# DLRM-style recommendation tower: embedding gathers, pairwise interactions, layer norms and MLP

A Trainium2 kernel in raw Bass, and a series of changes to it. Each change is traced through the code, then its result is given.

The kernel processes 512 samples in four groups of 128. The gpsimd queue gathers embedding rows, the tensor engine transposes, projects and forms the pairwise products in PSUM banks, and the scalar and vector engines copy, normalise and restack the results in SBUF. A software pipeline over `END` ticks fixes the program order of the tensor, scalar and vector engines, and a written-out tail finishes the last groups. For the last group, banks from earlier stages are reused: `f_bank` returns `PY[0]`, and `layer1`, `layer2` and `layer3` return `TU`, `PC`, `PF` and `PZ`. All ordering between engines, and much of that between dependent instructions of one engine, comes from counting semaphores that are never reset.

## The inputs

The reference program's inputs, by name, type and shape:

~~~text
r_dense_t: float32 [512, 256]
ids: int32 [512, 26]
tbl_0: float32 [1250, 64]
tbl_1: float32 [12500, 64]
tbl_2: float32 [12500, 64]
tbl_3: float32 [1250, 64]
tbl_4: float32 [12500, 64]
tbl_5: float32 [1250, 64]
tbl_6: float32 [1250, 64]
tbl_7: float32 [1000, 64]
tbl_8: float32 [1250, 64]
tbl_9: float32 [1250, 64]
tbl_10: float32 [1000, 64]
tbl_11: float32 [1250, 64]
tbl_12: float32 [1250, 64]
tbl_13: float32 [1000, 64]
tbl_14: float32 [1000, 64]
tbl_15: float32 [125000, 64]
tbl_16: float32 [125000, 64]
tbl_17: float32 [1000, 64]
tbl_18: float32 [12500, 64]
tbl_19: float32 [1250, 64]
tbl_20: float32 [1250, 64]
tbl_21: float32 [1000, 64]
tbl_22: float32 [125000, 64]
tbl_23: float32 [12500, 64]
tbl_24: float32 [12500, 64]
tbl_25: float32 [1000, 64]
W_top1: float32 [768, 512]
b_top1: float32 [512]
W_top2: float32 [512, 256]
b_top2: float32 [256]
W_top3: float32 [256, 1]
L0_rec_Wd: float32 [128, 256]
L0_rec_gd: float32 [128]
L0_rec_bd: float32 [128]
L0_rec_Ws: float32 [128, 64]
L0_rec_gs: float32 [128]
L0_rec_bs: float32 [128]
L0_rec_Wsi: float32 [32, 26]
L0_rec_gsi: float32 [32]
L0_rec_bsi: float32 [32]
L0_rec_Wl: float32 [512, 528]
L0_rec_gl: float32 [512]
L0_rec_bl: float32 [512]
~~~

## The kernel

This version passes the check below. Parts that the changes do not touch are left out, as marked.

~~~python
from contextlib import ExitStack
import numpy as np
import concourse.bass as bass
from concourse import mybir
ALU = mybir.AluOpType
ACT = mybir.ActivationFunctionType
AX_X = mybir.AxisListType.X
F32 = mybir.dt.float32
BF16 = mybir.dt.bfloat16
I32 = mybir.dt.int32
P = 128
EPS = 1e-5
B = 512
NF = 26
D = 64
E = 128
PR = 32
DENSE = 256
OUT = 512
KEPT = 384
H1 = 512
H2 = 256
GROUP = 128
NG = B // GROUP
TILES = GROUP * NF // P
PAIRS = TILES // 2
HALF = TILES // 2
QS = 16
QUARTERS = GROUP // QS
BLOCKS = QUARTERS // 2
QUAD = 4 * D
ITEMS = 2 * PR + 3
SLOTS = QS // 4
NB = GROUP // 4
KC = PR // 8
ROW_ONE, ROW_S, ROW_XS = 32, 64, 96
ROWS_X = ROW_XS + 1
def span(k):
    return P * k // NF, (P * k + P - 1) // NF
SPANS = [span(k)[1] - span(k)[0] + 1 for k in range(HALF)]
AT = [sum(SPANS[:k]) for k in range(HALF)]
NSPAN = sum(SPANS)
def pieces(k):
    lo, hi = span(k)
    out = []
    for c in range(BLOCKS):
        a, b = max(lo, QS * c), min(hi, QS * c + QS - 1)
        if a <= b:
            out.append((c, (a - QS * c) * PR, (b - a + 1) * PR, (AT[k] + a - lo) * PR))
    return out
LAST_PAIR = [(QS * NF * (c + 1) - 1) // P for c in range(BLOCKS)]
FIRST_PAIR = [QS * NF * c // P for c in range(BLOCKS)]
STEPS = NG * PAIRS
QUADS = STEPS // 2
QUADS_AHEAD = 3
TICKS = 4
END = 130
def pairs_at(tick, lag, n=STEPS):
    k, rest = divmod(tick - lag, TICKS)
    return [k] if rest == 0 and 0 <= k < n else []
def quads_at(tick, lag):
    return [k // 2 for k in pairs_at(tick, lag) if k % 2 == 0]
def blocks_at(tick, lag):
    return [BLOCKS * (k // PAIRS) + c for k in pairs_at(tick, lag) for c in range(BLOCKS) if LAST_PAIR[c] == k % PAIRS]
def groups_at(tick, lag, n=NG):
    return [g for g in range(n) if TICKS * PAIRS * (g + 1) + lag == tick]
def gram_entry(p, k):
    i, c = p % PR, KC * (p // PR) + k
    return None if i == c else (i, c) if i > c else (PR - 1 - i, PR - 1 - c)
STACKING = 16 * 2 * 4
COPIED = 2 * 4
ACT_PARTS = [(1, 1), (1, 2), (1, 3), (3, 2), (3, 3)]
POOL_PARTS = [(2, 0), (2, 1), (2, 2), (2, 3)]
DVE_PARTS = [(a, r) for a in range(4) for r in range(4) if (a, r) not in ACT_PARTS + POOL_PARTS]
EARLY = NB // 2
NTU, NPC = 2, 2
def wait_if_any(eng, semaphore, value):
    if value > 0:
        eng.wait_ge(semaphore, value)
def dlrm_tower(nc, t):
    ctx = ExitStack()
    with ctx:
        def sb(name, shape, dt=F32):
            return ctx.enter_context(nc.sbuf_tensor(name, shape, dt))
        def pb(name, shape):
            return ctx.enter_context(nc.psum_tensor(name, shape, F32))
        def sem(name):
            return ctx.enter_context(nc.semaphore(name))
# ... lines 89 to 103 left out
        T = sb("T", [P, GROUP // 2, ITEMS])
# ... lines 105 to 169 left out
        TU = [pb(f"tu{i}", [P, 512]) for i in range(NTU)]
        PC = [pb(f"pc{i}", [P, QS, PR]) for i in range(NPC)]
        PY = [pb(f"py{i}", [P, QS, PR]) for i in range(2)]
        PZ = pb("pz", [P, 512])
        PZv = PZ[:, 0:SLOTS * ITEMS].rearrange("p (b c) -> p c b", c=ITEMS)
        PF = pb("pf", [P, 512])
# ... lines 176 to 191 left out
        f_done = sem("f_done")
        tz_done = sem("tz_done")
        m1_done = sem("m1_done")
        m2_done = sem("m2_done")
        m3_done = sem("m3_done")
        x_done = sem("x_done")
# ... lines 198 to 201 left out
        w5_done = sem("w5_done")
        embT_ready = sem("embT_ready")
        wc_ready = sem("wc_ready")
        mbd_ready = sem("mbd_ready")
        u_sd_ready = sem("u_sd_ready")
        cs_ready = sem("cs_ready")
        ysq_ready = sem("ysq_ready")
        y_sd_ready = sem("y_sd_ready")
        xcol_ready = sem("xcol_ready")
        gram_ready = sem("gram_ready")
        f_sd_ready = sem("f_sd_ready")
        zT_ready = sem("zT_ready")
        h1_ready = sem("h1_ready")
        h2_ready = sem("h2_ready")
        y_ready = sem("y_ready")
        x_ms_ready = sem("x_ms_ready")
        xT_ready = sem("xT_ready")
        x_sd_ready = sem("x_sd_ready")
        xs_ready = sem("xs_ready")
        zx_xs_ready = sem("zx_xs_ready")
        wl5_ready = sem("wl5_ready")
        dve_setup = sem("dve_setup")
        wsT_ready = sem("wsT_ready")
        wbd_ready = sem("wbd_ready")
        wsi_ready = sem("wsi_ready")
# ... lines 227 to 251 left out
        stored = sem("stored")
        def f_bank(g):
            return PF if g < NG - 1 else PY[0][:, :, :].rearrange("p b c -> p (b c)")
        def folded(g, a, r, columns):
            at = PR * (a % 2) + KC * r
            of = gram[PR * a:PR * a + PR, g % 2, at:at + KC, columns]
            row, k, column = of.ap
            return bass.AP(of.tensor, of.offset, [row, (NB * (PR - KC - 2 * KC * r), 2), k, column])
        def layer1(g, m):
            return PF[:, P * m:P * m + P] if g < NG - 1 else [*TU, *(c[:, :, :].rearrange("p b c -> p (b c)") for c in PC)][m][:, 0:P]
        def layer2(g, m):
            return PF[:, P * m:P * m + P] if g < NG - 1 else [PF, PZ][m][:, 0:P]
        def layer3(g):
            return PF[0:1, 0:GROUP] if g < NG - 1 else TU[0][0:1, 0:GROUP]
        block = ctx.enter_context(nc.Block())
        @block.sync
        def _(sp):
            sp.dma_start(index_parts[:, :], t["index_parts"]).then_inc(l_ids, 16)
            sp.dma_start(proj_w[:, :], t["proj_w"]).then_inc(l_proj, 16)
            sp.dma_start(bias9[:, 0:E], t["bs"].partition_broadcast(P)).then_inc(l_nine, 16)
            sp.dma_start(sel9[:, :, :], t["sel9"]).then_inc(l_nine, 16)
            sp.wait_ge(gathered[0], 32)
            for dst, src in ((wl, "wl"), (wlx, "wlx"), (gb, "gb"), (sel, "sel"), (gbsi, "gbsi"), (mask, "mask"),
                             (glbl, "glbl"), (w1, "w1"), (b1, "b1"), (w2, "w2"), (b2, "b2"), (w3, "w3")):
                sp.dma_start(dst[tuple(slice(None) for _ in dst.shape)], t[src]).then_inc(l_late, 16)
            def stack(g, samples):
                sp.wait_ge(gram_ready, g * QUARTERS + samples.stop // SLOTS)
                wait_if_any(sp, f_done, g - 1)
                for a in range(2):
                    for r in range(4):
                        sp.dma_start(z[g % 2][PR * r:PR * r + PR, :, a, :, samples], folded(g, a, r, samples)).then_inc(stacked[g % 2], 16)
            for g in range(NG - 1):
                stack(g, slice(0, NB))
            sp.wait_ge(y_ready, NG)
            sp.dma_start(t["out"].rearrange("b one -> one b"), y_row[:, :]).then_inc(stored, 16)
            sp.wait_ge(stored, 16)
        @block.gpsimd
        def _(pool):
            pool.memset(eps[:, :], EPS).then_inc(consts_ready, 1)
            pool.memset(ones[:, :], 1.0).then_inc(consts_ready, 1)
            pool.memset(mbd[:, :], 0.0).then_inc(consts_ready, 1)
            pool.wait_ge(l_ids, 16)
            def gather(pairs):
                for pair in pairs:
                    g, j = divmod(pair, PAIRS)
                    if pair % 2 == 0:
                        wait_if_any(pool, t_done, pair // 2 + 1 - QUADS_AHEAD)
                    for half in range(2):
                        pool.indirect_dma_start(
                            emb[:, 2 * pair + half, :], None, t["tables"],
                            bass.IndirectOffsetOnAxis(ap=rows_at[:, 2 * g + half, j:j + 1], axis=0),
                        ).then_inc(gathered[pair], 16)
            pool.tensor_tensor(rows_at[:, :, :], ids.rearrange("p (h k) -> p h k", k=HALF),
                               bases.unsqueeze(1).to_broadcast([P, NG * TILES // HALF, HALF]),
                               ALU.add).then_inc(rows_ready, 1)
            pool.wait_ge(rows_ready, 1)
            gather(range(6))
            pool.memset(T[:, :, ITEMS - 1:ITEMS], 1.0).then_inc(consts_ready, 1)
            pool.memset(fold[:, :, :], 0.0).then_inc(consts_ready, 1)
            pool.memset(foldx[:, :], 0.0).then_inc(consts_ready, 1)
            for i in range(2):
                pool.memset(zx[i][:, :, :], 0.0).then_inc(consts_ready, 1)
            pool.wait_ge(consts_ready, 8)
            for i in range(2):
                pool.memset(zx[i][ROW_ONE:ROW_ONE + 1, :, :], 1.0).then_inc(consts_ready, 1)
            gather(range(6, STEPS))
            last = NG - 1
            pool.wait_ge(gram_ready, NG * QUARTERS - QUARTERS // 2)
            pool.wait_ge(f_done, last - 1)
            for a in range(4):
                for r in range(4):
                    pool.tensor_copy(z[last % 2][PR * r:PR * r + PR, :, a, :, 0:EARLY], folded(last, a, r, slice(0, EARLY)))
            pool.wait_ge(gram_ready, NG * QUARTERS)
            for a, r in POOL_PARTS:
                i = pool.tensor_copy(z[last % 2][PR * r:PR * r + PR, :, a, :, EARLY:], folded(last, a, r, slice(EARLY, NB)))
            i.then_inc(late_stacked, 1)
        @block.tensor
        def _(pe):
            def transposes(i):
                for half in range(2):
                    pe.wait_ge(gathered[2 * i + half], 32)
                    if half == 0:
                        wait_if_any(pe, multiplied, i + 1 - NTU)
                    mm = pe.transpose(TU[i % NTU][:, P * half:P * half + P],
                                      emb[:, 4 * i + 2 * half:4 * i + 2 * half + 2, :].rearrange("p t d -> p (t d)"), ident)
                mm.then_inc(t_done, 1)
            def spread_products(i):
                pe.wait_ge(embT_ready, i + 1)
                for half in range(2):
                    mm = pe.matmul(TU[i % NTU][:, QUAD + P * half:QUAD + P * half + P],
                                   embT[:, i % 2, P * half:P * half + P], mbd[:, :], start=True, stop=True)
                mm.then_inc(v_done, 1)
            def combine(step):
                g, j = divmod(step, PAIRS)
# ... lines 346 to 349 left out
                for c, col, n, at in pieces(j):
# ... lines 351 to 357 left out
                    if j == LAST_PAIR[c]:
                        mm.then_inc(c_done, 1)
            def project(m):
                pe.wait_ge(cs_ready, m + 1)
# ... lines 362 to 370 left out
                for half in range(2):
                    at = slice(D * half, D * half + D)
                    mm = pe.matmul(PY[half][:, :, :].rearrange("p b c -> p (b c)"), wg[at, :],
                                   cs[at, m % 2, :, :].rearrange("p b c -> p (b c)"),
                                   start=False, stop=True, skip_group_check=True)
                mm.then_inc(y_done, 1)
            def gram_products(m, half):
                pe.wait_ge(T_ready, 2 * m + half + 1)
# ... lines 379 to 382 left out
                for b in range(SLOTS):
                    for h in range(2):
                        of = T[:, at + 2 * b + h, :]
                        mm = pe.matmul(PZ[2 * PR * h:2 * PR * h + 2 * PR, ITEMS * b:ITEMS * (b + 1)],
                                       of[:, 0:2 * PR], of, start=True, stop=True)
                mm.then_inc(z_done, 1)
            def flat_layer(g, k):
                if k == 0:
# ... lines 391 to 395 left out
                        pe.wait_ge(wl5_ready, 1)
                        pe.wait_ge(wl_ready, KC)
                if k < KC:
                    pe.matmul(f_bank(g)[:, :], zm[g % 2][:, k, :, :].rearrange("p a b -> p (a b)"), wl[:, k, :],
                              start=(k == 0), stop=False)
                else:
                    pe.wait_ge(linear_ready, g + 1)
                    pe.matmul(f_bank(g)[:, :], zx[g % 2][0:ROWS_X, :, :].rearrange("p a b -> p (a b)"), wl5[0:ROWS_X, :],
                              start=False, stop=True).then_inc(f_done, 1)
            def z_transposes(g):
                pe.wait_ge(znorm_ready, g + 1)
                for c in range(KEPT // P):
                    mm = pe.transpose(f_bank(g)[:, P * c:P * c + P], znorm[:, P * c:P * c + P], ident)
                mm.then_inc(tz_done, 1)
            def mlp1(g, m):
                pe.wait_ge(zT_ready, g + 1)
                for c in (3, 4, 0, 1, 2):
                    rhs = zT[:, c, :] if c < 3 else denseT[:, c - 3, GROUP * g:GROUP * (g + 1)]
                    mm = pe.matmul(layer1(g, m), w1[:, c, P * m:P * m + P], rhs, start=(c == 3), stop=(c == 2))
                mm.then_inc(m1_done, 1)
            def mlp1_dense(g, m):
                for c in (3, 4):
                    pe.matmul(layer1(g, m), w1[:, c, P * m:P * m + P], denseT[:, c - 3, GROUP * g:GROUP * (g + 1)],
                              start=(c == 3), stop=False)
            def mlp1_rest(g, m):
                pe.wait_ge(zT_ready, g + 1)
                for c in range(3):
                    mm = pe.matmul(layer1(g, m), w1[:, c, P * m:P * m + P], zT[:, c, :], start=False, stop=(c == 2))
                mm.then_inc(m1_done, 1)
            def mlp2(g):
                if g < NG - 1:
                    pe.wait_ge(h1_ready, (g + 1) * (H1 // P))
                    for m in range(H2 // P):
                        for c in range(H1 // P):
                            mm = pe.matmul(layer2(g, m), w2[:, c, P * m:P * m + P], h1[:, c, :],
                                           start=(c == 0), stop=(c == H1 // P - 1))
                else:
                    pe.wait_ge(y_ready, g)
                    for c in range(H1 // P):
                        pe.wait_ge(h1_ready, g * (H1 // P) + c + 1)
                        for m in range(H2 // P):
                            mm = pe.matmul(layer2(g, m), w2[:, c, P * m:P * m + P], h1[:, c, :],
                                           start=(c == 0), stop=(c == H1 // P - 1))
                mm.then_inc(m2_done, 1)
            def mlp3(g):
                pe.wait_ge(h2_ready, g + 1)
                for c in range(H2 // P):
                    mm = pe.matmul(layer3(g), w3[:, c:c + 1], h2[:, c, :],
                                   start=(c == 0), stop=(c == H2 // P - 1))
                mm.then_inc(m3_done, 1)
            def bias_sums():
                pe.wait_ge(consts_ready, 2)
                pe.wait_ge(wsi_ready, 1)
                pe.matmul(PZ[:, 0:PR], ones[0:NF, :], wsi_rows[0:NF, 0, :], start=True, stop=True).then_inc(sc_done, 1)
            def spread_matrix():
                pe.wait_ge(l_proj, 16)
                pe.wait_ge(wsT_ready, 1)
                pe.transpose(TU[1][:, 0:P], wsT, ident).then_inc(wc_done, 1)
                pe.wait_ge(wc_ready, 1)
                pe.matmul(TU[1][:, P:2 * P], wc[:, :], wc[:, :], start=True, stop=True).then_inc(m_done, 1)
            def x_projected():
                pe.wait_ge(wd_ready, 1)
                pe.wait_ge(l_dense, 32)
                for g in range(NG):
                    for c in range(DENSE // P):
                        mm = pe.matmul(PF[:, E * g:E * g + E], denseT[:, c, GROUP * g:GROUP * (g + 1)], wdT[:, c, :],
                                       start=(c == 0), stop=(c == DENSE // P - 1))
                mm.then_inc(x_done, 1)
            def x_transposes():
                pe.wait_ge(x_rows_ready, 1)
                for g in range(NG):
                    mm = pe.transpose(PF[:, GROUP * g:GROUP * (g + 1)], x_rows[:, g, :], ident)
                mm.then_inc(xt_done, 1)
            def x_sums():
                pe.wait_ge(xT_ready, 1)
                pe.matmul(PF[0:1, :], ones[:, 0:1], xT[:, :], start=True, stop=True).then_inc(xs_done, 1)
            def folded_weights():
                pe.wait_ge(fold_ready, 1)
                pe.wait_ge(xs_ready, 1)
                for k in range(KC):
                    pe.matmul(PF[0:ROWS_X, :], fold[:, k, :], wl[:, k, :], start=(k == 0), stop=False)
                pe.matmul(PF[0:ROWS_X, :], foldx[:, :], wlx[:, :], start=False, stop=True).then_inc(w5_done, 1)
            spread_matrix()
            bias_sums()
            x_projected()
            x_transposes()
            transposes(0)
            spread_products(0)
            transposes(1)
            spread_products(1)
            for tick in range(END):
                for m in blocks_at(tick, 19):
                    gram_products(m, 1)
                for step in pairs_at(tick, 0):
                    combine(step)
                for g in groups_at(tick, 36, NG - 3):
                    flat_layer(g, 2)
                for g in groups_at(tick, 75, NG - 3):
                    mlp2(g)
# ... lines 495 to 603 left out
            mlp1_dense(last, 1)
            gram_products(end, 1)
            mlp1(last - 1, 1)
            mlp1_dense(last, 2)
            mlp1(last - 1, 2)
            mlp1(last - 1, 3)
            for k in range(5):
                flat_layer(last, k)
            mlp2(last - 1)
            z_transposes(last)
            mlp1_dense(last, 3)
            mlp3(last - 1)
            for k in range(4):
                mlp1_rest(last, k)
            mlp2(last)
            mlp3(last)
        @block.scalar
        def _(act):
            act.dma_start(comb_w[:, :], t["comb_w"]).then_inc(l_comb, 16)
            act.dma_start(wdT[:, :, :], t["wdT"]).then_inc(l_dense, 16)
            act.dma_start(denseT[:, :, :], t["denseT"]).then_inc(l_dense, 16)
            def spread_matrix():
                act.wait_ge(wc_done, 1)
                act.activation(wc[:, :], TU[1][:, 0:P], ACT.Copy, scale=float(E) ** -0.5).then_inc(wc_ready, 1)
                act.wait_ge(m_done, 1)
                act.wait_ge(consts_ready, 3)
                act.activation(mbd[0:D, 0:D], TU[1][0:D, P:P + D], ACT.Copy)
                act.activation(mbd[D:P, D:P], TU[1][D:P, P + D:2 * P], ACT.Copy).then_inc(mbd_ready, 1)
            def embT_copy(i):
                act.wait_ge(t_done, i + 1)
                act.activation(embT[:, i % 2, :], TU[i % NTU][:, 0:QUAD], ACT.Copy).then_inc(embT_ready, 1)
            def u_spread(i):
                act.wait_ge(u_ms_ready, i + 1)
                act.activation(u_sd[:, i % 2, :], u_ms[:, i % 2, :], ACT.Sqrt).then_inc(u_sd_ready, 1)
            def c_copy(m):
                act.wait_ge(c_done, m + 1)
                wait_if_any(act, y_done, m - 1)
                act.activation(cs[:, m % 2, :, :], PC[m % NPC][:, :, :], ACT.Copy).then_inc(cs_ready, 1)
            def y_square(m):
                act.wait_ge(y_done, m + 1)
                for half in range(2):
                    act.activation(ysq[:, half, :, :], PY[half][:, :, :], ACT.Square,
                                   scale=float(PR) ** -0.5).then_inc(ysq_ready, 1)
            def y_spread(m):
                act.wait_ge(y_ms_ready, 2 * m + 2)
                act.activation(y_sd[:, m % 2, :, :], y_ms[:, m % 2, :, :], ACT.Sqrt, bias=eps[:, :]).then_inc(y_sd_ready, 1)
            def gram_copy(m, half):
                g, q = m // BLOCKS, 2 * (m % BLOCKS) + half
                act.wait_ge(z_done, 2 * m + half + 1)
                wait_if_any(act, stacked[g % 2], STACKING * (g // 2))
                act.activation(gram[:, g % 2, :, SLOTS * q:SLOTS * (q + 1)], PZv,
                               ACT.Copy).then_inc(gram_ready, 1)
            def x_columns(g):
                wait_if_any(act, z_done, g * QUARTERS)
                act.activation(T[:, :, 2 * PR:2 * PR + 2].rearrange("p (b h) s -> p b h s", h=2),
                               xT[:, GROUP * g:GROUP * (g + 1)].rearrange("p (h s b) -> p b h s", h=2, s=2), ACT.Copy).then_inc(xcol_ready, 1)
            def x_sums_copy(g):
                act.wait_ge(consts_ready, 10)
                act.wait_ge(xs_ready, 1)
                wait_if_any(act, f_done, g - 1)
                act.activation(zx[g % 2][ROW_XS:ROW_XS + 1, :, :].rearrange("p a b -> p (a b)"),
                               xs[ROW_XS:ROW_XS + 1, g, :, :].rearrange("p a b -> p (a b)"),
                               ACT.Copy).then_inc(zx_xs_ready, 1)
            def f_spread(g):
                act.wait_ge(f_mv_ready, g + 1)
                act.activation(f_sd[:, :], f_mv[:, 1:2], ACT.Sqrt, bias=eps[:, :]).then_inc(f_sd_ready, 1)
            def z_scaled(g):
                act.wait_ge(l_late, 16 * 12)
                act.wait_ge(tz_done, g + 1)
                for c in range(KEPT // P):
                    a = act.activation(zT[:, c, :], f_bank(g)[:, P * c:P * c + P], ACT.Identity, scale=glbl[:, 0, c:c + 1], bias=glbl[:, 1, c:c + 1])
                a.then_inc(zT_ready, 1)
            def h1_relu(g):
                if g < NG - 1:
                    act.wait_ge(m1_done, (g + 1) * (H1 // P))
                for m in range(H1 // P):
                    if g == NG - 1:
                        act.wait_ge(m1_done, g * (H1 // P) + m + 1)
                    act.activation(h1[:, m, :], layer1(g, m), ACT.Relu, bias=b1[:, m:m + 1]).then_inc(h1_ready, 1)
            def h2_relu(g):
                act.wait_ge(m2_done, g + 1)
                for m in range(H2 // P):
                    a = act.activation(h2[:, m, :], layer2(g, m), ACT.Relu, bias=b2[:, m:m + 1])
                a.then_inc(h2_ready, 1)
            def y_copy(g):
                act.wait_ge(m3_done, g + 1)
                act.activation(y_row[0:1, GROUP * g:GROUP * (g + 1)], layer3(g),
                               ACT.Copy).then_inc(y_ready, 1)
            def xs_copy():
                act.wait_ge(xs_done, 1)
                act.activation(xs[ROW_XS:ROW_XS + 1, :, :, :].rearrange("p g a b -> p (g a b)"), PF[0:1, :],
                               ACT.Copy).then_inc(xs_ready, 1)
            def wl5_copy():
                act.wait_ge(w5_done, 1)
                act.activation(wl5[0:ROWS_X, :], PF[0:ROWS_X, :], ACT.Copy).then_inc(wl5_ready, 1)
            def stack_copy(g, k):
                act.wait_ge(gram_ready, QUARTERS * (g + 1))
                wait_if_any(act, merged, g - 1)
                a, r = 2 + k // 4, k % 4
                act.activation(z[g % 2][PR * r:PR * r + PR, :, a, :, :], folded(g, a, r, slice(0, NB)),
                               ACT.Copy).then_inc(copied, 1)
            def late_stack(g, samples):
                act.wait_ge(gram_ready, QUARTERS * (g + 1))
                for a, r in ACT_PARTS:
                    i = act.activation(z[g % 2][PR * r:PR * r + PR, :, a, :, samples], folded(g, a, r, samples), ACT.Copy)
                i.then_inc(late_stacked, 1)
            def x_spread():
                act.wait_ge(x_done, 1)
                for g in range(NG):
                    a = act.activation(xsq[:, g, :], PF[:, E * g:E * g + E], ACT.Square, scale=float(E) ** -0.5,
                                       accum_out=x_ms[:, g:g + 1])
                a.then_inc(x_ms_ready, 1)
                act.wait_ge(x_ms_ready, 1)
                act.activation(x_sd[:, :], x_ms[:, :], ACT.Sqrt, bias=eps[:, :]).then_inc(x_sd_ready, 1)
            def x_scaled():
                act.wait_ge(xt_done, 1)
                act.activation(xT[:, :], PF[:, :], ACT.Identity, scale=gdbd[:, 0:1],
                               bias=gdbd[:, 1:2]).then_inc(xT_ready, 1)
            spread_matrix()
            x_spread()
            embT_copy(0)
            x_scaled()
            embT_copy(1)
            u_spread(0)
            embT_copy(2)
            u_spread(1)
            for tick in range(END):
                if tick == 9:
                    xs_copy()
                for m in blocks_at(tick, 5):
                    y_spread(m)
                for g in groups_at(tick, 66, NG - 3):
                    h1_relu(g)
                for i in quads_at(tick, -19):
                    embT_copy(i)
                for m in blocks_at(tick, 15):
# ... lines 740 to 745 left out
                for i in quads_at(tick, -10):
                    u_spread(i)
                for m in blocks_at(tick, 11):
                    gram_copy(m, 0)
# ... lines 750 to 753 left out
                for g in groups_at(tick, 71, NG - 3):
                    h2_relu(g)
                for g in groups_at(tick, 44, NG - 3):
                    f_spread(g)
# ... lines 758 to 813 left out
            stack_copy(last - 1, 6)
            h2_relu(1)
            gram_copy(end - 3, 1)
            stack_copy(last - 1, 7)
            c_copy(end - 1)
            gram_copy(end - 2, 0)
            y_copy(1)
            u_spread(QUADS - 1)
            y_square(end - 1)
            y_spread(end - 1)
# ... lines 824 to 826 left out
            y_square(end)
            gram_copy(end - 1, 0)
            z_scaled(last - 1)
            y_spread(end)
            gram_copy(end - 1, 1)
            gram_copy(end, 0)
            gram_copy(end, 1)
            x_sums_copy(last)
            late_stack(last, slice(EARLY, NB))
            h1_relu(last - 1)
            f_spread(last)
            h2_relu(last - 1)
            z_scaled(last)
            y_copy(last - 1)
            h1_relu(last)
            h2_relu(last)
            y_copy(last)
        @block.vector
        def _(dve):
            steps = [0]
            def chain(ins):
                steps[0] += 1
                ins.then_inc(dve_setup, 1)
                dve.wait_ge(dve_setup, steps[0])
            def bias_parts():
                dve.wait_ge(l_nine, 32)
                dve.wait_ge(l_comb, 16)
                dve.wait_ge(sc_done, 1)
                chain(dve.tensor_copy(bias9[:, E:], PZ[:, 0:PR]))
                chain(dve.tensor_copy(part[:, 0, :], bias9[:, :]))
                chain(dve.tensor_tensor(rest[:, 0, :], bias9[:, :], part[:, 0, :], ALU.subtract))
                chain(dve.tensor_copy(part[:, 1, :], rest[:, 0, :]))
                chain(dve.tensor_tensor(rest[:, 1, :], rest[:, 0, :], part[:, 1, :], ALU.subtract))
                chain(dve.tensor_copy(part[:, 2, :], rest[:, 1, :]))
                chain(dve.tensor_tensor(chosen[:, :, :], part[:, :, :], sel9[:, :, :], ALU.mult))
                chain(dve.tensor_reduce(acc9[:, :], chosen[:, :, :].rearrange("p i w -> p w i"), AX_X, ALU.add))
                chain(dve.tensor_copy(bias_l[:, :], acc9[:, 0:E]))
                dve.tensor_copy(bias_r[:, :, :], acc9[:, E:].unsqueeze(1).to_broadcast([P, QS, PR])).then_inc(bias_ready, 1)
            def place(k):
                if k == 0:
                    dve.wait_ge(wsi_ready, 1)
                n = SPANS[k]
                dve.tensor_tensor(wbd[:, AT[k]:AT[k] + n, :], wsi_rows[:, k, :].unsqueeze(1).to_broadcast([P, n, PR]),
                                  in_span[:, AT[k]:AT[k] + n].unsqueeze(2).to_broadcast([P, n, PR]),
                                  ALU.mult).then_inc(wbd_ready, 1)
            def x_normalised():
                dve.wait_ge(x_sd_ready, 1)
                dve.reciprocal(x_r[:, :], x_sd[:, :]).then_inc(x_r_ready, 1)
                dve.wait_ge(x_r_ready, 1)
                dve.tensor_tensor(x_rows[:, :, :], PF[:, :].rearrange("p (g e) -> p g e", e=E),
                                  x_r[:, :].unsqueeze(2).to_broadcast([P, NG, E]), ALU.mult).then_inc(x_rows_ready, 1)
            def fold_weights():
                dve.wait_ge(l_late, 16 * 12)
                dve.wait_ge(consts_ready, 10)
                ga, gB, ba, bB = (gb[:, i, :] for i in range(4))
                chain(dve.tensor_tensor(gg[:, 0, :], ga, gB, ALU.mult))
# ... lines 883 to 894 left out
            def scale_wl(k):
                dve.wait_ge(w5_done, 1)
                dve.tensor_scalar(wl[:, k, :], wl[:, k, :], gg[:, 0, k:k + 1], None, ALU.mult).then_inc(wl_ready, 1)
            def centre_ws():
                dve.wait_ge(l_proj, 16)
                chain(dve.tensor_reduce(ws_m[:, :], wsT, AX_X, ALU.add))
                chain(dve.tensor_scalar(ws_m[:, :], ws_m[:, :], -1.0 / E, None, ALU.mult))
                dve.tensor_tensor(wsT, wsT, ws_m[:, :].to_broadcast([P, E]), ALU.add).then_inc(wsT_ready, 1)
            def centre_wsi():
                dve.wait_ge(l_comb, 16)
                chain(dve.tensor_reduce(wsi_m[:, :], wsi_rows, AX_X, ALU.add))
                chain(dve.tensor_scalar(wsi_m[:, :], wsi_m[:, :], -1.0 / PR, None, ALU.mult))
                dve.tensor_tensor(wsi_rows, wsi_rows, wsi_m[:, :].unsqueeze(2).to_broadcast([P, HALF, PR]),
                                  ALU.add).then_inc(wsi_ready, 1)
            def centre_wd():
                dve.wait_ge(l_dense, 32)
                chain(dve.tensor_reduce(wd_m[:, :], wdT[:, :, :], AX_X, ALU.add))
                chain(dve.tensor_scalar(wd_m[:, :], wd_m[:, :], -1.0 / E, None, ALU.mult))
                dve.tensor_tensor(wdT[:, :, :], wdT[:, :, :], wd_m[:, :].unsqueeze(2).to_broadcast([P, DENSE // P, E]),
                                  ALU.add).then_inc(wd_ready, 1)
            def gamma_weights():
                dve.wait_ge(wsT_ready, 1)
                dve.tensor_tensor(wg[:, :], wsT, gs_b, ALU.mult).then_inc(wg_ready, 1)
            def u_sums(i):
                dve.wait_ge(v_done, i + 1)
                dve.tensor_tensor(prod[:, i % 2, :], TU[i % NTU][:, QUAD:2 * QUAD],
                                  emb[:, 4 * i:4 * i + 4, :].rearrange("p t d -> p (t d)"), ALU.mult).then_inc(multiplied, 1)
                dve.wait_ge(multiplied, i + 1)
                dve.tensor_reduce(u_sum[:, i % 2, :], prod[:, i % 2, :].rearrange("p (t d) -> p t d", d=D), AX_X,
                                  ALU.add).then_inc(u_sum_ready, 1)
                dve.wait_ge(u_sum_ready, i + 1)
                dve.tensor_scalar(u_ms[:, i % 2, :], u_sum[:, i % 2, :], 0.0, EPS, ALU.max, ALU.add).then_inc(u_ms_ready, 1)
            def scale_rows(i):
                dve.wait_ge(u_sd_ready, i + 1)
                dve.reciprocal(u_r[:, i % 2, :], u_sd[:, i % 2, :]).then_inc(u_r_ready, 1)
                dve.wait_ge(u_r_ready, i + 1)
                rows = emb[:, 4 * i:4 * i + 4, :]
                dve.tensor_tensor(rows, rows, u_r[:, i % 2, :].unsqueeze(2).to_broadcast([P, 4, D]),
                                  ALU.mult).then_inc(scaled, 1)
            def y_sums(m):
                for half in range(2):
                    dve.wait_ge(ysq_ready, 2 * m + half + 1)
                    dve.tensor_reduce(y_ms[:, m % 2, half, :], ysq[:, half, :, :], AX_X, ALU.add).then_inc(y_ms_ready, 1)
            def normalise(m):
                dve.wait_ge(y_sd_ready, m + 1)
# ... lines 940 to 942 left out
                for half in range(2):
                    to = T[:, at + QS // 2 * half:at + QS // 2 * (half + 1), 0:2 * PR].rearrange("p b (s c) -> p b s c", s=2)
                    dve.tensor_tensor(to, PY[half][:, :, :].rearrange("p (b s) c -> p b s c", s=2),
                                      y_r[:, m % 2, half, :].rearrange("p (b s) -> p b s", s=2).unsqueeze(3)
                                      .to_broadcast([P, QS // 2, 2, PR]), ALU.mult).then_inc(T_ready, 1)
            def merge(g):
                if g < NG - 1:
                    dve.wait_ge(stacked[g % 2], STACKING * (g // 2 + 1))
                    dve.wait_ge(copied, COPIED * (g + 1))
                else:
                    dve.wait_ge(late_stacked, 3)
                dve.stream_shuffle(zm[g % 2][:, ::-1, :, :].rearrange("p k a b -> p a k b"), z[g % 2][:, 1, :, :, :],
# ... lines 955 to 958 left out
            def late_stack(g, samples):
                dve.wait_ge(gram_ready, QUARTERS * (g + 1))
                for a, r in DVE_PARTS:
                    i = dve.tensor_copy(z[g % 2][PR * r:PR * r + PR, :, a, :, samples], folded(g, a, r, samples))
                i.then_inc(late_stacked, 1)
            def z_stats(g):
                dve.wait_ge(f_done, g + 1)
                dve.bn_stats(f_bn[:, :], f_bank(g)[:, :]).then_inc(f_bn_ready, 1)
                dve.wait_ge(f_bn_ready, g + 1)
                dve.bn_aggr(f_mv[:, :], f_bn[:, :]).then_inc(f_mv_ready, 1)
            def z_normalised(g):
                dve.wait_ge(f_sd_ready, g + 1)
                dve.reciprocal(f_r[:, :], f_sd[:, :]).then_inc(f_r_ready, 1)
                dve.wait_ge(f_r_ready, g + 1)
                dve.tensor_scalar(znorm[:, :], f_bank(g)[:, 0:KEPT], f_mv[:, 0:1], f_r[:, :],
                                  ALU.subtract, ALU.mult).then_inc(znorm_ready, 1)
            def linear_features(g, a):
                if a == 0:
                    dve.wait_ge(gram_ready, (g + 1) * QUARTERS)
                    wait_if_any(dve, f_done, g - 1)
                of = gram[PR * a:PR * a + PR, g % 2, :, :]
                dve.tensor_copy(zx[g % 2][0:PR, a, :], of[:, 2 * PR + a % 2, :])
                i = dve.tensor_copy(zx[g % 2][ROW_S:ROW_S + PR, a, :], of[:, ITEMS - 1, :])
                if a == 3:
                    i.then_inc(linear_ready, 1)
            centre_ws()
            centre_wsi()
            centre_wd()
            bias_parts()
            x_normalised()
            gamma_weights()
            for k in range(12):
                place(k)
            u_sums(0)
            place(12)
            scale_rows(0)
            for tick in range(END):
                if tick == 15:
                    fold_weights()
                for m in blocks_at(tick, 11):
                    normalise(m)
                for m in blocks_at(tick, 8):
                    y_sums(m)
                for g in groups_at(tick, 52, NG - 3):
                    z_normalised(g)
                for g in groups_at(tick, 32, NG - 3):
                    linear_features(g, 3)
# ... lines 1006 to 1059 left out
            y_sums(end - 1)
            normalise(end - 1)
            z_stats(last - 1)
            z_normalised(last - 1)
            y_sums(end)
            normalise(end)
            late_stack(last, slice(EARLY, NB))
            merge(last)
            for k in range(4):
                linear_features(last, k)
            z_stats(last)
            z_normalised(last)
def layouts(inputs):
    f32 = np.float32
    a = {k: np.asarray(v) for k, v in inputs.items()}
    tables = [a[f"tbl_{f}"] for f in range(NF)]
    base = np.cumsum([0] + [x.shape[0] for x in tables[:-1]]).astype(np.int32)
    row = np.arange(HALF * P)
    out = {"tables": np.concatenate(tables, axis=0)}
    half, c, b, s = np.meshgrid(np.arange(2), np.arange(BLOCKS), np.arange(SLOTS), np.arange(4), indexing="ij")
    order = (NB * s + SLOTS * (2 * c + half) + b).reshape(-1)
    ids = a["ids"].reshape(NG, GROUP, NF)[:, order].reshape(NG * TILES, P).T
    out["index_parts"] = np.concatenate([ids, base[row % NF].reshape(HALF, P).T], axis=1)
    wsT = np.concatenate([a["L0_rec_Ws"].T] * 2, axis=0)
    out["proj_w"] = np.concatenate([np.eye(P, dtype=f32), wsT], axis=1)
    in_span = np.zeros((P, NSPAN), f32)
    for k in range(HALF):
        for p in range(P):
            in_span[p, AT[k] + (P * k + p) // NF - span(k)[0]] = 1
    wsi_rows = a["L0_rec_Wsi"].T[(row % NF).reshape(HALF, P).T]
    out["comb_w"] = np.concatenate([wsi_rows.reshape(P, HALF * PR), in_span, np.tile(a["L0_rec_gs"], (P, 1)),
                                    a["L0_rec_gd"][:, None], a["L0_rec_bd"][:, None]], axis=1)
    out["bs"] = a["L0_rec_bs"]
    sel9 = np.zeros((2, D, 3, E + PR), f32)
    for i in range(9):
        sel9[:, i, i // 3, :E] = sel9[:, i, i % 3, E:] = 1
    out["sel9"] = sel9.reshape(P, 3, E + PR)
    out["wdT"] = np.ascontiguousarray(a["L0_rec_Wd"].T.reshape(DENSE // P, P, E).transpose(1, 0, 2))
    out["denseT"] = np.ascontiguousarray(a["r_dense_t"].T.reshape(DENSE // P, P, B).transpose(1, 0, 2))
    wl_in, gsi, bsi = a["L0_rec_Wl"], a["L0_rec_gsi"], a["L0_rec_bsi"]
    wl = np.zeros((P, KC, OUT), f32)
    gb = np.zeros((P, 4, KC), f32)
    sel = np.zeros((P, 2, KC, PR), f32)
    mask = np.zeros((P, KC), np.int32)
    for p in range(P):
        for k in range(KC):
            if gram_entry(p, k):
                i, c = gram_entry(p, k)
                wl[p, k, :] = wl_in[:, (i + 1) * i // 2 + c + 1]
                gb[p, :, k] = gsi[c], gsi[i], bsi[c], bsi[i]
                sel[p, 0, k, c] = sel[p, 1, k, i] = 1
                mask[p, k] = p % PR > KC * (p // PR) + k
    out |= {"wl": wl, "gb": gb, "sel": sel, "mask": mask}
    out["wlx"] = np.stack([wl_in[:, (i + 1) * i // 2] for i in range(PR)], axis=0)
    out["gbsi"] = np.stack([gsi, bsi], axis=1)
    glbl = np.stack([a["L0_rec_gl"][:KEPT], a["L0_rec_bl"][:KEPT]])
    out["glbl"] = np.ascontiguousarray(glbl.reshape(2, KEPT // P, P).transpose(2, 0, 1))
    w1 = np.concatenate([a["W_top1"][:KEPT], a["W_top1"][OUT:]], axis=0)
    out["w1"] = np.ascontiguousarray(w1.reshape(-1, P, H1).transpose(1, 0, 2))
    out["b1"] = np.ascontiguousarray(a["b_top1"].reshape(-1, P).T)
    out["w2"] = np.ascontiguousarray(a["W_top2"].reshape(-1, P, H2).transpose(1, 0, 2))
    out["b2"] = np.ascontiguousarray(a["b_top2"].reshape(-1, P).T)
    out["w3"] = np.ascontiguousarray(a["W_top3"].reshape(-1, P).T)
    return out
def kernel(**inputs):
# ... lines 1125 to 1128 left out
    t = {k[:-5]: nc.dram_tensor(k, v.shape, mybir.dt.from_np(v.dtype), kind="ExternalInput").ap()
         for k, v in arrays.items()}
    t["out"] = nc.dram_tensor("y_dram", (B, 1), F32, kind="ExternalOutput").ap()
# ... lines 1132 to 1135 left out
~~~

## The check

Each version is built for the chip and then run in the instruction-level simulator with its race detector on. The run must end, and the outputs must be finite and agree with the reference within bounds. A version can fail by a data race (a PSUM bank conflict among them), a semaphore race, a deadlock, NaN or inf, wrong values, a read of memory that it has not written, or a refusal by the build. The simulator fills memory that was never written with NaN and refuses most reads of bytes that still belong to an earlier tile.

## Change 1, to the kernel above

~~~diff
--- before.py
+++ after.py
@@ -211,6 +211,9 @@
         gram_ready = sem("gram_ready")
         f_sd_ready = sem("f_sd_ready")
         zT_ready = sem("zT_ready")
+        zT_even, zT_odd = sem("zT_even"), sem("zT_odd")
+        h1_even, h1_odd = sem("h1_even"), sem("h1_odd")
+        h2_even, h2_odd = sem("h2_even"), sem("h2_odd")
         h1_ready = sem("h1_ready")
         h2_ready = sem("h2_ready")
         y_ready = sem("y_ready")
@@ -405,7 +408,8 @@
             def z_transposes(g):
                 pe.wait_ge(znorm_ready, g + 1)
                 for c in range(KEPT // P):
-                    mm = pe.transpose(f_bank(g)[:, P * c:P * c + P], znorm[:, P * c:P * c + P], ident)
+                    to = PZ if g == NG - 1 and c == 1 else f_bank(g)
+                    mm = pe.transpose(to[:, P * c:P * c + P], znorm[:, P * c:P * c + P], ident)
                 mm.then_inc(tz_done, 1)
             def mlp1(g, m):
                 pe.wait_ge(zT_ready, g + 1)
@@ -432,13 +436,17 @@
                 else:
                     pe.wait_ge(y_ready, g)
                     for c in range(H1 // P):
-                        pe.wait_ge(h1_ready, g * (H1 // P) + c + 1)
+                        pe.wait_ge(h1_odd if c % 2 else h1_even, c // 2 + 1)
                         for m in range(H2 // P):
                             mm = pe.matmul(layer2(g, m), w2[:, c, P * m:P * m + P], h1[:, c, :],
                                            start=(c == 0), stop=(c == H1 // P - 1))
                 mm.then_inc(m2_done, 1)
             def mlp3(g):
-                pe.wait_ge(h2_ready, g + 1)
+                if g < NG - 1:
+                    pe.wait_ge(h2_ready, g + 1)
+                else:
+                    pe.wait_ge(h2_even, 1)
+                    pe.wait_ge(h2_odd, 1)
                 for c in range(H2 // P):
                     mm = pe.matmul(layer3(g), w3[:, c:c + 1], h2[:, c, :],
                                    start=(c == 0), stop=(c == H2 // P - 1))
@@ -972,6 +980,16 @@
                 dve.wait_ge(f_r_ready, g + 1)
                 dve.tensor_scalar(znorm[:, :], f_bank(g)[:, 0:KEPT], f_mv[:, 0:1], f_r[:, :],
                                   ALU.subtract, ALU.mult).then_inc(znorm_ready, 1)
+            def odd_z_scaled(g):
+                dve.wait_ge(tz_done, g + 1)
+                dve.tensor_scalar(zT[:, 1, :], PZ[:, P:2 * P], glbl[:, 0, 1:2], glbl[:, 1, 1:2], ALU.mult, ALU.add).then_inc(zT_odd, 1)
+            def odd_h1_relu(g):
+                for m in (1, 3):
+                    dve.wait_ge(m1_done, g * (H1 // P) + m + 1)
+                    dve.tensor_scalar(h1[:, m, :], layer1(g, m), b1[:, m:m + 1], 0.0, ALU.add, ALU.max).then_inc(h1_odd, 1)
+            def odd_h2_relu(g):
+                dve.wait_ge(m2_done, g + 1)
+                dve.tensor_scalar(h2[:, 1, :], layer2(g, 1), b2[:, 1:2], 0.0, ALU.add, ALU.max).then_inc(h2_odd, 1)
             def linear_features(g, a):
                 if a == 0:
                     dve.wait_ge(gram_ready, (g + 1) * QUARTERS)
@@ -1069,6 +1087,9 @@
                 linear_features(last, k)
             z_stats(last)
             z_normalised(last)
+            odd_z_scaled(last)
+            odd_h1_relu(last)
+            odd_h2_relu(last)
 def layouts(inputs):
     f32 = np.float32
     a = {k: np.asarray(v) for k, v in inputs.items()}
~~~

For the last group, the change sends one transposed chunk to `PZ`, adds three odd-chunk functions on the vector engine, and makes `mlp2` and `mlp3` wait on even and odd semaphores. Two things are to be checked: whether `h1_even` and `h2_even` are incremented up to the values that the tensor engine awaits, and whether every write to `zT[:, 1, :]` is ordered against the others and its readers.

`mlp2(last)` waits for `h1_even` at 1 and 2, and `mlp3(last)` for `h2_even` at 1. The diff introduces both names and uses them only in their allocation and these waits; `h1_relu` and `h2_relu` still increment `h1_ready` and `h2_ready`. The counts of `h1_even` and `h2_even` stay at 0, which would park the tensor engine. That wait stands behind `mlp1_rest`, which needs `zT_ready` at 4 and thus a finished `z_scaled(last)`.

`zT[:, 1, :]` has two writers. `z_scaled(last)` on the scalar engine still loops over `c` = 0, 1, 2 and fills chunk 1 from `PY[0]`. `odd_z_scaled(last)` on the vector engine fills the same bytes from `PZ[:, P:2 * P]`. Each waits for `tz_done` at 4, and neither waits for the other's `zT_ready` or `zT_odd`. The Trainium skill ("Trainium Architecture — The Big Picture") says that engines run in parallel and synchronise only through semaphores.

The two writes race on `zT`, before the tensor engine reaches `h1_even`. Their sources differ, so a chip could keep the untransposed data.

Verdict: it fails with a data race.

Result: the version failed with a data race.

~~~text
RaceCondition: Single-core race (core 0)
WRITE(zT) without proper synchronization with prior op WRITE(zT) which is DVE instruction #323, but this WRITE is only synchronized with DVE instructions through #322.
Prior Instruction I-2559 : DVE TensorScalarPtr wait:S[tz_done]>=4 out=[dt.float32@zT_set+128:[[384, 128], [1, 128]]] in=[dt.float32@pz_set+128:[[512, 128], [1, 128]], dt.float32@glbl_set+1:[[6, 128], [1, 1]], dt.float32@glbl_set+4:[[6, 128], [1, 1]]] op0=AluOpType.mult reverse0=False op1=AluOpType.add reverse1=False apply_transpose=False is_tensor_scalar_addr=False is_scalar_tensor_tensor=False is_tensor_tensor_scan=False negate_second_output=False  update:S[zT_odd]++1
[cut]
~~~

## Change 2, to the kernel above

~~~diff
--- before.py
+++ after.py
@@ -211,6 +211,9 @@
         gram_ready = sem("gram_ready")
         f_sd_ready = sem("f_sd_ready")
         zT_ready = sem("zT_ready")
+        zT_even, zT_odd = sem("zT_even"), sem("zT_odd")
+        h1_even, h1_odd = sem("h1_even"), sem("h1_odd")
+        h2_even, h2_odd = sem("h2_even"), sem("h2_odd")
         h1_ready = sem("h1_ready")
         h2_ready = sem("h2_ready")
         y_ready = sem("y_ready")
@@ -405,7 +408,8 @@
             def z_transposes(g):
                 pe.wait_ge(znorm_ready, g + 1)
                 for c in range(KEPT // P):
-                    mm = pe.transpose(f_bank(g)[:, P * c:P * c + P], znorm[:, P * c:P * c + P], ident)
+                    to = PZ if g == NG - 1 and c == 1 else f_bank(g)
+                    mm = pe.transpose(to[:, P * c:P * c + P], znorm[:, P * c:P * c + P], ident)
                 mm.then_inc(tz_done, 1)
             def mlp1(g, m):
                 pe.wait_ge(zT_ready, g + 1)
@@ -417,11 +421,12 @@
                 for c in (3, 4):
                     pe.matmul(layer1(g, m), w1[:, c, P * m:P * m + P], denseT[:, c - 3, GROUP * g:GROUP * (g + 1)],
                               start=(c == 3), stop=False)
-            def mlp1_rest(g, m):
-                pe.wait_ge(zT_ready, g + 1)
-                for c in range(3):
+            def mlp1_rest(g, c):
+                pe.wait_ge(zT_odd if c % 2 else zT_even, c // 2 + 1)
+                for m in range(H1 // P):
                     mm = pe.matmul(layer1(g, m), w1[:, c, P * m:P * m + P], zT[:, c, :], start=False, stop=(c == 2))
-                mm.then_inc(m1_done, 1)
+                    if c == 2:
+                        mm.then_inc(m1_done, 1)
             def mlp2(g):
                 if g < NG - 1:
                     pe.wait_ge(h1_ready, (g + 1) * (H1 // P))
@@ -432,13 +437,17 @@
                 else:
                     pe.wait_ge(y_ready, g)
                     for c in range(H1 // P):
-                        pe.wait_ge(h1_ready, g * (H1 // P) + c + 1)
+                        pe.wait_ge(h1_odd if c % 2 else h1_even, c // 2 + 1)
                         for m in range(H2 // P):
                             mm = pe.matmul(layer2(g, m), w2[:, c, P * m:P * m + P], h1[:, c, :],
                                            start=(c == 0), stop=(c == H1 // P - 1))
                 mm.then_inc(m2_done, 1)
             def mlp3(g):
-                pe.wait_ge(h2_ready, g + 1)
+                if g < NG - 1:
+                    pe.wait_ge(h2_ready, g + 1)
+                else:
+                    pe.wait_ge(h2_even, 1)
+                    pe.wait_ge(h2_odd, 1)
                 for c in range(H2 // P):
                     mm = pe.matmul(layer3(g), w3[:, c:c + 1], h2[:, c, :],
                                    start=(c == 0), stop=(c == H2 // P - 1))
@@ -478,8 +487,8 @@
             spread_matrix()
             bias_sums()
             x_projected()
+            transposes(0)
             x_transposes()
-            transposes(0)
             spread_products(0)
             transposes(1)
             spread_products(1)
@@ -613,8 +622,8 @@
             z_transposes(last)
             mlp1_dense(last, 3)
             mlp3(last - 1)
-            for k in range(4):
-                mlp1_rest(last, k)
+            for c in range(3):
+                mlp1_rest(last, c)
             mlp2(last)
             mlp3(last)
         @block.scalar
@@ -685,6 +694,18 @@
                 for m in range(H2 // P):
                     a = act.activation(h2[:, m, :], layer2(g, m), ACT.Relu, bias=b2[:, m:m + 1])
                 a.then_inc(h2_ready, 1)
+            def even_z_scaled(g):
+                act.wait_ge(tz_done, g + 1)
+                for c in (0, 2):
+                    act.activation(zT[:, c, :], f_bank(g)[:, P * c:P * c + P], ACT.Identity, scale=glbl[:, 0, c:c + 1],
+                                   bias=glbl[:, 1, c:c + 1]).then_inc(zT_even, 1)
+            def even_h1_relu(g):
+                for m in (0, 2):
+                    act.wait_ge(m1_done, g * (H1 // P) + m + 1)
+                    act.activation(h1[:, m, :], layer1(g, m), ACT.Relu, bias=b1[:, m:m + 1]).then_inc(h1_even, 1)
+            def even_h2_relu(g):
+                act.wait_ge(m2_done, g + 1)
+                act.activation(h2[:, 0, :], layer2(g, 0), ACT.Relu, bias=b2[:, 0:1]).then_inc(h2_even, 1)
             def y_copy(g):
                 act.wait_ge(m3_done, g + 1)
                 act.activation(y_row[0:1, GROUP * g:GROUP * (g + 1)], layer3(g),
@@ -723,8 +744,8 @@
             x_spread()
             embT_copy(0)
             x_scaled()
+            u_spread(0)
             embT_copy(1)
-            u_spread(0)
             embT_copy(2)
             u_spread(1)
             for tick in range(END):
@@ -836,10 +857,10 @@
             h1_relu(last - 1)
             f_spread(last)
             h2_relu(last - 1)
-            z_scaled(last)
+            even_z_scaled(last)
             y_copy(last - 1)
-            h1_relu(last)
-            h2_relu(last)
+            even_h1_relu(last)
+            even_h2_relu(last)
             y_copy(last)
         @block.vector
         def _(dve):
@@ -972,6 +993,16 @@
                 dve.wait_ge(f_r_ready, g + 1)
                 dve.tensor_scalar(znorm[:, :], f_bank(g)[:, 0:KEPT], f_mv[:, 0:1], f_r[:, :],
                                   ALU.subtract, ALU.mult).then_inc(znorm_ready, 1)
+            def odd_z_scaled(g):
+                dve.wait_ge(tz_done, g + 1)
+                dve.tensor_scalar(zT[:, 1, :], PZ[:, P:2 * P], glbl[:, 0, 1:2], glbl[:, 1, 1:2], ALU.mult, ALU.add).then_inc(zT_odd, 1)
+            def odd_h1_relu(g):
+                for m in (1, 3):
+                    dve.wait_ge(m1_done, g * (H1 // P) + m + 1)
+                    dve.tensor_scalar(h1[:, m, :], layer1(g, m), b1[:, m:m + 1], 0.0, ALU.add, ALU.max).then_inc(h1_odd, 1)
+            def odd_h2_relu(g):
+                dve.wait_ge(m2_done, g + 1)
+                dve.tensor_scalar(h2[:, 1, :], layer2(g, 1), b2[:, 1:2], 0.0, ALU.add, ALU.max).then_inc(h2_odd, 1)
             def linear_features(g, a):
                 if a == 0:
                     dve.wait_ge(gram_ready, (g + 1) * QUARTERS)
@@ -985,9 +1016,11 @@
             centre_wsi()
             centre_wd()
             bias_parts()
+            gamma_weights()
+            for k in range(5):
+                place(k)
             x_normalised()
-            gamma_weights()
-            for k in range(12):
+            for k in range(5, 12):
                 place(k)
             u_sums(0)
             place(12)
@@ -1069,6 +1102,9 @@
                 linear_features(last, k)
             z_stats(last)
             z_normalised(last)
+            odd_z_scaled(last)
+            odd_h1_relu(last)
+            odd_h2_relu(last)
 def layouts(inputs):
     f32 = np.float32
     a = {k: np.asarray(v) for k, v in inputs.items()}
~~~

The change splits the last group's scaling and relu steps between the scalar and vector engines, makes `mlp1_rest` take one chunk and loop over `m`, and reorders some start-up calls on three engines. Two things are to be checked: whether `PZ` is free of pending readers when `z_transposes(last)` and then `mlp2(last)` write it, and whether the reordered start-up waits of `transposes(0)`, `u_spread(0)` and `x_normalised` form no cycle.

`gram_copy` reads `PZ`, and `linear_features(last, 0)` awaits all 32 of its `gram_ready` increments. `linear_ready`, `f_done`, `f_mv_ready`, `f_sd_ready` and `znorm_ready` then lead to `z_transposes(last)`. The new reader, `odd_z_scaled`, increments `zT_odd`, and `mlp1_rest(last, 1)` awaits that 1 before `mlp2(last)` writes `PZ`. So `PZ` is free both times. The split counts match: `zT_even` reaches 2 for waits of 1 and 2, `h1_even` and `h1_odd` reach 2 each, `h2_even` and `h2_odd` 1 each, and `m1_done` gains one per `m`. The vector engine's new writes of `zT`, `h1` and `h2` wait for `tz_done`, `m1_done` and `m2_done`, raised by tensor instructions that follow the previous group's reads of those tiles.

`transposes(0)` awaits only `gathered[0]` and `gathered[1]`, whose gathers skip the `t_done` wait. `x_normalised` awaits `x_sd_ready`, which follows `x_done` from the earlier `x_projected`; the five `place` calls before it need only `wsi_ready`. Its `x_rows_ready` releases `x_transposes`. `embT_copy(0)` then feeds `spread_products(0)`, whose `v_done` feeds `u_sums(0)` and so `u_spread(0)`. None of these needs `embT_copy(1)`, whose `t_done` of 2 comes from `transposes(1)`. No cycle closes.

Verdict: it passes the check.

Result: the version passed the check.

## Change 3, on top of change 2

~~~diff
--- before.py
+++ after.py
@@ -487,8 +487,8 @@
             spread_matrix()
             bias_sums()
             x_projected()
+            x_transposes()
             transposes(0)
-            x_transposes()
             spread_products(0)
             transposes(1)
             spread_products(1)
@@ -744,8 +744,8 @@
             x_spread()
             embT_copy(0)
             x_scaled()
+            embT_copy(1)
             u_spread(0)
-            embT_copy(1)
             embT_copy(2)
             u_spread(1)
             for tick in range(END):
@@ -1016,11 +1016,9 @@
             centre_wsi()
             centre_wd()
             bias_parts()
+            x_normalised()
             gamma_weights()
-            for k in range(5):
-                place(k)
-            x_normalised()
-            for k in range(5, 12):
+            for k in range(12):
                 place(k)
             u_sums(0)
             place(12)
~~~

The change moves `x_transposes` back before `transposes(0)`, `embT_copy(1)` back before `u_spread(0)`, and `x_normalised` back before `gamma_weights` and all the `place` calls. Two things are to be checked: whether the three engines' start-up waits can all be met in this order, and whether `x_transposes` overwrites `PF` only after `x_normalised` has read it.

`x_projected` raises `x_done` to 1 and `x_spread` answers with `x_sd_ready`. `x_normalised`, which now follows `bias_parts`, awaits that and raises `x_rows_ready`; `bias_parts` itself awaits `sc_done` from `bias_sums`, ahead of `x_projected`. `x_transposes` then raises `xt_done`, and `transposes(0)` raises `t_done` to 1 for `embT_copy(0)`. `x_scaled` finds `xt_done` at 1. `spread_products(0)` awaits `embT_ready` at 1 and raises `v_done`; `transposes(1)` raises `t_done` to 2 for `embT_copy(1)`. `u_sums(0)` awaits `v_done` at 1 and supplies `u_ms_ready` for `u_spread(0)`. Each wait is met by something that needs only steps already taken.

The last instruction of `x_normalised` reads all of `PF` and carries the increment of `x_rows_ready`, and `x_transposes` waits for that 1 before it writes `PF`. The scalar engine's reads in `x_spread` end before `x_ms_ready`, which precedes `x_sd_ready` and so that increment. The overwrite follows every read of the projected values.

Verdict: it passes the check.

Result: the version passed the check.

## Change 4, on top of change 3

~~~diff
--- before.py
+++ after.py
@@ -857,10 +857,10 @@
             h1_relu(last - 1)
             f_spread(last)
             h2_relu(last - 1)
-            even_z_scaled(last)
+            z_scaled(last)
             y_copy(last - 1)
-            even_h1_relu(last)
-            even_h2_relu(last)
+            h1_relu(last)
+            h2_relu(last)
             y_copy(last)
         @block.vector
         def _(dve):
~~~

The change replaces the scalar engine's final `even_z_scaled`, `even_h1_relu` and `even_h2_relu` calls with `z_scaled`, `h1_relu` and `h2_relu`. Two things are to be checked: whether `zT[:, 1, :]` and the odd chunks of `h1` are each written by one engine or by ordered writers, and whether `zT_even`, `h1_even` and `h2_even` reach the values that `mlp1_rest`, `mlp2` and `mlp3` await.

`z_scaled(last)` on the scalar engine waits for `tz_done` at 4 and writes `zT` chunks 0, 1 and 2, chunk 1 from `PY[0]` columns 128 to 255. The vector engine of the version it starts from still runs `odd_z_scaled(last)`, which waits for the same `tz_done` at 4 and writes `zT[:, 1, :]` from `PZ`. Neither waits for the other's `zT_ready` or `zT_odd`. Two unordered writes meet on chunk 1, a data race on `zT`; on a chip the values differ, because the transposed chunk is only in `PZ`. `h1_relu` and `odd_h1_relu` share chunks 1 and 3 of `h1` in the same way.

`zT_even`, `h1_even` and `h2_even` were incremented by the three `even_` functions, which are now defined but not called. `mlp1_rest(last, 0)` waits for `zT_even` at 1 and would park the tensor engine, so `m1_done` would not reach the 13 that `h1_relu(last)` needs.

The race comes first: `tz_done` has released both writers of `zT` already, and neither of them waits for anything behind the parked wait.

Verdict: it fails with a data race.

Result: the version failed with a data race.

~~~text
RaceCondition: Single-core race (core 0)
WRITE(zT) without proper synchronization with prior op WRITE(zT) which is DVE instruction #323, but this WRITE is only synchronized with DVE instructions through #322.
Prior Instruction I-2558 : DVE TensorScalarPtr wait:S[tz_done]>=4 out=[dt.float32@zT_set+128:[[384, 128], [1, 128]]] in=[dt.float32@pz_set+128:[[512, 128], [1, 128]], dt.float32@glbl_set+1:[[6, 128], [1, 1]], dt.float32@glbl_set+4:[[6, 128], [1, 1]]] op0=AluOpType.mult reverse0=False op1=AluOpType.add reverse1=False apply_transpose=False is_tensor_scalar_addr=False is_scalar_tensor_tensor=False is_tensor_tensor_scan=False negate_second_output=False  update:S[zT_odd]++1
[cut]
~~~
